# Re-timing of the table-doubling chain on the vector engine and of the table transposes, standard deviation and statistics transpose in the per-pair schedule

A Trainium2 kernel in raw Bass, reviewed for correctness before it was run.

## The reference

~~~python
import numpy as np
import jax
import jax.numpy as jnp
def _softmax(x, axis=-1):
    return jax.nn.softmax(x, axis=axis)
def _gelu(x):
    return jax.nn.gelu(x, approximate=True)
def _silu(x):
    return jax.nn.silu(x)
def _sigmoid(x):
    return jax.nn.sigmoid(x)
def _layernorm(x, axis=-1, eps=1e-05):
    m = jnp.mean(x, axis=axis, keepdims=True)
    v = jnp.var(x, axis=axis, keepdims=True)
    return (x - m) / jnp.sqrt(v + eps)
def _scatter_add(tgt, idx, src, axis=0):
    return tgt.at[idx].add(src)
def _segment_sum(src, seg, n):
    return jax.ops.segment_sum(src, seg, n)
kernel_name = 'mk_adj_resnorm_d2_adj_r2_9ab0fc'
def setup_inputs(seed: int=0):
    np.random.seed(seed)
    _w = jnp.asarray
    def _rec_inputs():
        import jax
        import jax.numpy as jnp
        _gk = jax.random.key(seed)
        x = -0.003407 + 1.001 * jax.random.normal(jax.random.fold_in(_gk, 1), (32, 256, 64), jnp.float32)
        _a = jax.random.bernoulli(jax.random.fold_in(_gk, 2), 0.0625, (32, 256, 256))
        _a = jnp.logical_or(_a, jnp.swapaxes(_a, -1, -2))
        _a = jnp.logical_or(_a, jnp.eye(256, dtype=bool))
        _af = _a.astype(jnp.float32)
        adj = _af
        return (x, adj)
    x, adj = _rec_inputs()
    def _L0_gnn_setup():
        import jax, jax.numpy as jnp
        import numpy as np
        B, N, DIN, DOUT = (8, 128, 64, 64)
        AVG_D_LOG = 4.86
        EPS = 1e-05
        NEG_BIG = 1000000000.0
        N_AGG, N_SCALE = (4, 3)
        def _pna_forward(x, adj, W_pre, b_pre, W_post, b_post):
            n = adj.shape[1]
            h_i = jnp.broadcast_to(x[:, :, None, :], (x.shape[0], n, n, x.shape[-1]))
            h_j = jnp.broadcast_to(x[:, None, :, :], (x.shape[0], n, n, x.shape[-1]))
            h_cat = jnp.concatenate([h_i, h_j], axis=-1)
            h_mod = jnp.einsum('bnme,ed->bnmd', h_cat, W_pre) + b_pre
            deg = adj.sum(-1)
            deg_safe = jnp.maximum(deg, 1.0)[..., None]
            mask = (adj > 0)[..., None]
            s1 = jnp.einsum('bnm,bnmd->bnd', adj, h_mod)
            mean = s1 / deg_safe
            s2 = jnp.einsum('bnm,bnmd->bnd', adj, h_mod * h_mod)
            var = jax.nn.relu(s2 / deg_safe - mean * mean)
            std = jnp.sqrt(var + EPS)
            mx = jnp.max(jnp.where(mask, h_mod, -NEG_BIG), axis=2)
            mn = jnp.min(jnp.where(mask, h_mod, NEG_BIG), axis=2)
            m = jnp.concatenate([mean, mx, mn, std], axis=-1)
            log_deg = jnp.log(deg + 1.0)[..., None]
            amp = m * (log_deg / AVG_D_LOG)
            att = m * (AVG_D_LOG / jnp.maximum(log_deg, EPS))
            m_all = jnp.concatenate([m, amp, att], axis=-1)
            m_cat = jnp.concatenate([x, m_all], axis=-1)
            return jnp.einsum('bne,ed->bnd', m_cat, W_post) + b_post
        key = jax.random.key(seed)
        k1, k2, k3, k4, k5, k6 = jax.random.split(key, 6)
        inp = jax.random.normal(k1, (B, N, DIN), dtype=jnp.float32)
        adj = jax.random.randint(k2, (B, N, N), 0, 2).astype(jnp.float32)
        W_pre = jax.random.normal(k3, (2 * DIN, DIN), dtype=jnp.float32) / np.sqrt(2 * DIN)
        b_pre = jnp.zeros((DIN,), dtype=jnp.float32)
        post_in = (N_AGG * N_SCALE + 1) * DIN
        W_post = jax.random.normal(k4, (post_in, DOUT), dtype=jnp.float32) / np.sqrt(post_in)
        b_post = jnp.zeros((DOUT,), dtype=jnp.float32)
        return {'input': inp, 'adj': adj, 'W_pre': W_pre, 'b_pre': b_pre, 'W_post': W_post, 'b_post': b_post}
    _L0_gnn_all = _L0_gnn_setup()
    _L0_gnn_in = {k: v for k, v in _L0_gnn_all.items() if k in ('W_pre', 'b_pre', 'W_post', 'b_post')}
    del _L0_gnn_all
    def _L1_gnn_setup():
        import jax, jax.numpy as jnp
        import numpy as np
        B, N, H = (4, 2048, 64)
        key = jax.random.key(seed)
        ks = jax.random.split(key, 12)
        s = 1.0 / np.sqrt(H)
        h = jax.random.normal(ks[0], (B, N, H), dtype=jnp.float32)
        A = jax.random.uniform(ks[1], (B, N, N), dtype=jnp.float32)
        W1 = jax.random.normal(ks[2], (H, H), dtype=jnp.float32) * s
        b1 = jnp.zeros((H,), dtype=jnp.float32)
        W2 = jax.random.normal(ks[3], (H, H), dtype=jnp.float32) * s
        b2 = jnp.zeros((H,), dtype=jnp.float32)
        W_ih = jax.random.normal(ks[4], (3 * H, H), dtype=jnp.float32) * s
        b_ih = jnp.zeros((3 * H,), dtype=jnp.float32)
        W_hh = jax.random.normal(ks[5], (3 * H, H), dtype=jnp.float32) * s
        b_hh = jnp.zeros((3 * H,), dtype=jnp.float32)
        return {'h': h, 'A': A, 'W1': W1, 'b1': b1, 'W2': W2, 'b2': b2, 'W_ih': W_ih, 'b_ih': b_ih, 'W_hh': W_hh, 'b_hh': b_hh}
    _L1_gnn_all = _L1_gnn_setup()
    _L1_gnn_in = {k: v for k, v in _L1_gnn_all.items() if k in ('W1', 'b1', 'W2', 'b2', 'W_ih', 'b_ih', 'W_hh', 'b_hh')}
    del _L1_gnn_all
    return {'x': x, 'adj': adj, 'L0_gnn_W_pre': _L0_gnn_in['W_pre'], 'L0_gnn_b_pre': _L0_gnn_in['b_pre'], 'L0_gnn_W_post': _L0_gnn_in['W_post'], 'L0_gnn_b_post': _L0_gnn_in['b_post'], 'L1_gnn_W1': _L1_gnn_in['W1'], 'L1_gnn_b1': _L1_gnn_in['b1'], 'L1_gnn_W2': _L1_gnn_in['W2'], 'L1_gnn_b2': _L1_gnn_in['b2'], 'L1_gnn_W_ih': _L1_gnn_in['W_ih'], 'L1_gnn_b_ih': _L1_gnn_in['b_ih'], 'L1_gnn_W_hh': _L1_gnn_in['W_hh'], 'L1_gnn_b_hh': _L1_gnn_in['b_hh']}
def reference(x, adj, L0_gnn_W_pre, L0_gnn_b_pre, L0_gnn_W_post, L0_gnn_b_post, L1_gnn_W1, L1_gnn_b1, L1_gnn_W2, L1_gnn_b2, L1_gnn_W_ih, L1_gnn_b_ih, L1_gnn_W_hh, L1_gnn_b_hh):
    import jax
    import jax.numpy as jnp
    def _L0_gnn_ref(input, adj, W_pre, b_pre, W_post, b_post):
        import jax, jax.numpy as jnp
        import numpy as np
        B, N, DIN, DOUT = (8, 128, 64, 64)
        AVG_D_LOG = 4.86
        EPS = 1e-05
        NEG_BIG = 1000000000.0
        N_AGG, N_SCALE = (4, 3)
        def _pna_forward(x, adj, W_pre, b_pre, W_post, b_post):
            n = adj.shape[1]
            h_i = jnp.broadcast_to(x[:, :, None, :], (x.shape[0], n, n, x.shape[-1]))
            h_j = jnp.broadcast_to(x[:, None, :, :], (x.shape[0], n, n, x.shape[-1]))
            h_cat = jnp.concatenate([h_i, h_j], axis=-1)
            h_mod = jnp.einsum('bnme,ed->bnmd', h_cat, W_pre) + b_pre
            deg = adj.sum(-1)
            deg_safe = jnp.maximum(deg, 1.0)[..., None]
            mask = (adj > 0)[..., None]
            s1 = jnp.einsum('bnm,bnmd->bnd', adj, h_mod)
            mean = s1 / deg_safe
            s2 = jnp.einsum('bnm,bnmd->bnd', adj, h_mod * h_mod)
            var = jax.nn.relu(s2 / deg_safe - mean * mean)
            std = jnp.sqrt(var + EPS)
            mx = jnp.max(jnp.where(mask, h_mod, -NEG_BIG), axis=2)
            mn = jnp.min(jnp.where(mask, h_mod, NEG_BIG), axis=2)
            m = jnp.concatenate([mean, mx, mn, std], axis=-1)
            log_deg = jnp.log(deg + 1.0)[..., None]
            amp = m * (log_deg / AVG_D_LOG)
            att = m * (AVG_D_LOG / jnp.maximum(log_deg, EPS))
            m_all = jnp.concatenate([m, amp, att], axis=-1)
            m_cat = jnp.concatenate([x, m_all], axis=-1)
            return jnp.einsum('bne,ed->bnd', m_cat, W_post) + b_post
        return _pna_forward(input, adj, W_pre, b_pre, W_post, b_post)
    def _L1_gnn_ref(h, A, W1, b1, W2, b2, W_ih, b_ih, W_hh, b_hh):
        import jax, jax.numpy as jnp
        import numpy as np
        B, N, H = (4, 2048, 64)
        m = jax.nn.relu(jnp.einsum('bnh,hk->bnk', h, W1) + b1)
        m = jax.nn.relu(jnp.einsum('bnh,hk->bnk', m, W2) + b2)
        msg = jax.nn.relu(jnp.einsum('bij,bjh->bih', A, m))
        gi = jnp.einsum('bnh,gh->bng', msg, W_ih) + b_ih
        gh = jnp.einsum('bnh,gh->bng', h, W_hh) + b_hh
        i_r, i_z, i_n = jnp.split(gi, 3, axis=-1)
        h_r, h_z, h_n = jnp.split(gh, 3, axis=-1)
        r = jax.nn.sigmoid(i_r + h_r)
        z = jax.nn.sigmoid(i_z + h_z)
        n = jnp.tanh(i_n + r * h_n)
        return (1.0 - z) * n + z * h
    x = _layernorm(x + _L0_gnn_ref(x, adj, L0_gnn_W_pre, L0_gnn_b_pre, L0_gnn_W_post, L0_gnn_b_post), axis=-1)
    x = _layernorm(x + _L1_gnn_ref(x, adj, L1_gnn_W1, L1_gnn_b1, L1_gnn_W2, L1_gnn_b2, L1_gnn_W_ih, L1_gnn_b_ih, L1_gnn_W_hh, L1_gnn_b_hh), axis=-1)
    return x
_drawn_inputs = setup_inputs
def setup_inputs(seed=0):
    import zlib
    import numpy as np
    out = dict(_drawn_inputs(seed))
    spreads = {'L0_gnn_b_pre': (0.0, 0.1),
     'L0_gnn_b_post': (0.0, 0.1),
     'L1_gnn_b1': (0.0, 0.1),
     'L1_gnn_b2': (0.0, 0.1),
     'L1_gnn_b_ih': (0.0, 0.684),
     'L1_gnn_b_hh': (0.0, 0.8)}
    factors = {}
    for name, (base, spread) in spreads.items():
        noise = np.random.default_rng([zlib.crc32(name.encode()), seed]).standard_normal(out[name].shape)
        drawn = base * np.exp(spread * noise) if base else spread * noise
        out[name] = jnp.asarray(drawn.astype(out[name].dtype))
    for name, factor in factors.items():
        out[name] = (out[name] * factor).astype(out[name].dtype)
    return out
~~~

## The kernel before

This version passed the check below.

Parts that the change does not touch are left out, as marked.

~~~python
from contextlib import ExitStack
import numpy as np
import concourse.bass as bass
from concourse import mybir
from concourse.alu_op_type import AluOpType as ALU
F32 = mybir.dt.float32
BF16 = mybir.dt.bfloat16
ACT = mybir.ActivationFunctionType
AX_X = mybir.AxisListType.X
B, N, D = 32, 256, 64
P = 128
H = N // P
T = B * H
GS = 5
PAT = 1 << GS
PARTS = 3
KR = PARTS * PAT
GT = 4
NT = 13
NG = NT * GT
TA = 8
NEG = -1.0e9
EPS = 1e-5
AVG = 4.86
SPANS = [g for g in range(NG) if GS * g < P <= GS * g + GS - 1]
NPAIR = B // 2
TB = 2 * H
def match_blocks():
    blocks = []
    for g in range(NG):
        for half in range(H):
            if any(half * P <= m < (half + 1) * P for m in range(GS * g, min(GS * g + GS, N))):
                blocks.append((g, half))
    return blocks
BLOCKS = match_blocks()
def match_constants():
    w = np.zeros((P, len(BLOCKS), KR), np.float32)
    for i, (g, half) in enumerate(BLOCKS):
        for j in range(GS):
            m = GS * g + j - half * P
            if 0 <= m < P and GS * g + j < N:
                for r in range(KR):
                    w[m, i, r] = 1.0 if (r % PAT) >> j & 1 else -1.0
    bias = np.array([[1.0 - bin(r % PAT).count("1")] for r in range(KR)], np.float32)
    return w, bias
PROLOGUE = 12
FULL = 2 * (NT + 8) + 6
def pair_flags(j):
    return (j > 0, j < NPAIR - 1) if isinstance(j, int) else (True, True)
def pair_steps(j):
    before, more = pair_flags(j)
    s = [[[] for _ in range(NT)] for _ in range(2)]
    for b in range(2):
        for t in range(NT - 1):
            s[b][t].append(("M", t + 1))
        if b == 0 or more:
            s[b][NT - 1].append(("M0", 0))
            s[b][1].insert(0, ("AT", 0))
            s[b][6].insert(0, ("SQ", 0))
            s[b][10].append(("STD", 0))
            s[b][11].append(("MST", 0))
        if b == 1 or before:
            s[b][2].insert(0, ("U", 0))
        if more:
            s[b][3].insert(0, ("XT", 0))
            s[b][4].insert(0, ("V", 0))
            s[b][8].insert(0, ("TPA", 0))
            s[b][9].insert(0, ("TPB", 0))
    if before:
        s[1][0].insert(0, ("HT", 0))
        s[1][1].insert(0, ("M1", 0))
        s[1][3].insert(0, ("M2", 0))
        s[1][9].insert(0, ("MSG", 0))
        s[1][11].append(("GA", 0))
        s[1][12].append(("GB", 0))
    return s
def pool_base(j):
    if not isinstance(j, int):
        return j * FULL + (pool_base(1) - FULL)
    if j == 0:
        return PROLOGUE
    return pool_base(j - 1) + sum(1 for g in pair_steps(j - 1) for t in g for name, _ in t if name != "STD")
def pool_order(j):
    base = pool_base(j)
    parity = (base if isinstance(j, int) else pool_base(1) + FULL * 3) % 2
    at, order, where = 0, [], {}
    for b, graph in enumerate(pair_steps(j)):
        order.append([])
        for tile in graph:
            row = []
            for name, t in tile:
                if name == "STD":
                    row.append((name, t, None, None))
                    continue
                row.append((name, t, base + at, (parity + at) % 2))
                where[(b, name, t)] = base + at
                at += 1
            order[b].append(row)
    where[(0, "M", 0)] = base - 1
    where[(1, "M", 0)] = where[(0, "M0", 0)]
    return order, where
END = pool_base(NPAIR)
def build(nc, x, adj, w_pre, b_pre, w_post, b_post, w1, b1, w2, b2, w_ih, b_ih, w_hh, b_hh,
          ident_c, match_c, mbias_c, out):
    ctx = ExitStack()
    with ctx:
        def sb(name, shape, dt=F32):
            return ctx.enter_context(nc.sbuf_tensor(name, shape, dt))
        def sem(name):
            return ctx.enter_context(nc.semaphore(name))
        ident = sb("ident", [P, P])
        match = sb("match", [P, len(BLOCKS), KR], BF16)
        mbias = sb("mbias", [KR, 1])
        eps_col = sb("eps_col", [P, 1])
        m_half = sb("m_half", [P, TB])
        ones_col = sb("ones_col", [P, 1], BF16)
        wc_pm = sb("wc_pm", [D, 2 * D])
        w_tok = sb("w_tok", [D + 1, 2 * D])
        w_ext = sb("w_ext", [P, 3 * D])
        w_ms = sb("w_ms", [P, 3 * D])
        w_sum = sb("w_sum", [D, 3 * D])
        w_x = sb("w_x", [D + 1, 3 * D])
        wa_t = sb("wa_t", [D, D + 1])
        w1_s = sb("w1_s", [P, D])
        b1_s = sb("b1_s", [D, 1])
        w2_s = sb("w2_s", [D + 1, D])
        w_gru = sb("w_gru", [P, 4 * D])
        gru_raw = sb("gru_raw", [96, 2, 2, D])
        b_gru = sb("b_gru", [1, 4 * D])
        b_res = sb("b_res", [1, 2, 4 * D])
        b_row = sb("b_row", [1, PARTS, 4 * D], BF16)
        b_parts = sb("b_parts", [PARTS, 4 * D], BF16)
        ones_p = sb("ones_p", [PARTS, P], BF16)
# ... lines 134 to 144 left out
        x_u = sb("x_u", [D + 1, N])
        c_val = sb("c_val", [P, NG * GS])
        c_sq = [sb(f"c_sq{i}", [P, H, 2 * D]) for i in range(2)]
        a_tok = [sb(f"a_tok{i}", [P, H, D]) for i in range(2)]
# ... lines 149 to 192 left out
        main_ps = [ctx.enter_context(nc.psum_tensor(f"main_ps{i}", [P, 1024], F32)) for i in range(2)]
        pool_ps = [ctx.enter_context(nc.psum_tensor(f"pool_ps{i}", [P, 1024], F32)) for i in range(2)]
# ... lines 195 to 204 left out
        emptied = sem("emptied")
        c_ready = sem("c_ready")
        selected = sem("selected")
        folded = sem("folded")
# ... lines 209 to 217 left out
        STATS, SPLITS = 8, 4
        ZD = GT * PARTS * 16
        G_PRE = 10
# ... lines 221 to 227 left out
        V_H, V_O, G_H, G_O, A_H, A_O = 11, 8, 5, 4, 2, 2
        block = ctx.enter_context(nc.Block())
        N_CONSTS = 16 * (1 + 6 + 15 + 6 + 4)
# ... lines 231 to 233 left out
        def _(sp):
# ... lines 235 to 262 left out
            def lay_table(k, b, first=False):
                sp.wait_ge(split, (k + 1) * SPLITS)
                sp.nop(nofuse=True)
                if not first:
                    sp.wait_ge(selected, (k - 1) * NT)
                    sp.nop(nofuse=True)
                for q in range(GT):
                    for part in range(PARTS):
                        sp.dma_start(sel[b][PAT * part:PAT * (part + 1), q, :],
                                     tab_p[PAT * q:PAT * (q + 1), part, :]).then_inc(sel_ld[b], 16)
            def keep_adj(g, b, k):
                sp.wait_ge(emptied, k + 1)
                sp.nop(nofuse=True)
                sp.dma_start(adjt_all[:, bass.ds(g, 1), :].rearrange("p a n -> p (a n)"),
                             adj_tb[b][:].rearrange("p h n -> p (h n)")).then_inc(adj_kept, 16)
            def keep_x(b, k):
                sp.wait_ge(emptied, k + 1)
                sp.nop(nofuse=True)
                sp.dma_start(x_d[b][:], x_t[:]).then_inc(x_kept, 16)
            def lay_x(g, b, k):
                if k is not None:
                    sp.wait_ge(emptied, k + 1)
                    sp.nop(nofuse=True)
                sp.wait_ge(x_kept, g * 16 + 16)
                sp.nop(nofuse=True)
                sp.dma_start(x_u[:], x_d[b][:]).then_inc(xu_s, 16)
                sp.wait_ge(xu_s, g * 16 + 16)
                sp.nop(nofuse=True)
            def load_adj(g, b):
                sp.dma_start(adj_in[b][:], adj[bass.ds(g, 1)].rearrange("a (h p) m -> p (a h) m", p=P)
# ... lines 293 to 297 left out
            def store(q):
                sp.wait_ge(v_o, q * V_O + V_O)
                sp.nop(nofuse=True)
                sp.dma_start(tiles[:, bass.ds(q * TB, TB), :], y_out[:]).then_inc(out_st, 16)
            def pair(j):
                _, where = pool_order(j)
                before, more = pair_flags(j)
                for b in range(2):
                    g = j * 2 + b
                    if b == 0 or more:
                        keep_adj(g + 1, 1 - b, where[(b, "AT", 0)])
                    lay_x(g, b, where.get((b, "U", 0)))
                    if more:
                        keep_x(b, where[(b, "XT", 0)])
                    if b == 0 or more:
                        lay_table(g + 1, 1 - b, first=isinstance(j, int) and g == 0)
                    if more:
                        load_adj(g + 2, b)
                    if b == 0 and more or b == 1 and (not isinstance(j, int) or j < NPAIR - 2):
                        load_x(g + 3, 1 - b)
                    if b == 0 and (not isinstance(j, int) or j > 1):
                        store(j - 2)
            sp.dma_start(adj_in[1][:], adj[1].rearrange("(h p) m -> p h m", p=P)).then_inc(adj_ld[1], 16)
# ... lines 321 to 324 left out
            for part in range(PARTS):
                sp.dma_start(b_parts[part:part + 1, :], b_row[:, part, :]).then_inc(bias_ld, 16)
            lay_table(0, 0, first=True)
            keep_adj(0, 0, 8)
            pair(0)
# ... lines 330 to 338 left out
        def _(pe):
            def slot_free(k):
                if not (isinstance(k, int) and k < 2):
                    pe.wait_ge(emptied, k - 1)
            def adj_transpose(b, loads, k, s):
                pe.wait_ge(adj_ld[b], loads * 16)
                slot_free(k)
                for half in range(H):
                    for nh in range(H):
                        o = pool_ps[s][:, half * N + nh * P:half * N + (nh + 1) * P]
                        i = pe.transpose(o, adj_in[b][:, nh, half * P:(half + 1) * P], ident[:])
                        if half == H - 1 and nh == H - 1:
                            i.then_inc(filled, 1)
            def neighbour_sums(b, k, s, k_at):
# ... lines 353 to 370 left out
            def x_transpose(b, loads, k, s):
                pe.wait_ge(x_ld[b], loads * 16)
                slot_free(k)
                pe.nop(nofuse=True)
                for nh in range(H):
                    i = pe.transpose(pool_ps[s][0:D, nh * P:(nh + 1) * P], x_tok[b][:, nh, :], ident[:])
                i.then_inc(filled, 1)
            def values(k, s, k_xt):
                pe.wait_ge(emptied, k_xt + 1)
                slot_free(k)
                pe.matmul(pool_ps[s][:, 0:N], wc_pm[:], x_t[0:D, :], start=True, stop=True)
                for nh in range(H):
                    i = pe.matmul(pool_ps[s][:, 512 + nh * 2 * D:512 + (nh + 1) * 2 * D],
                                  x_t[:, nh * P:(nh + 1) * P], w_tok[:], start=True, stop=True)
                i.then_inc(filled, 1)
            def table_transpose(g, k, s, t0, t1):
                pe.wait_ge(tabled, g * GS + GS)
                slot_free(k)
                for t in range(t0, t1):
# ... lines 390 to 400 left out
            def select_tile(j, b, t, k_m):
                if t == 0:
                    pe.wait_ge(sel_ld[b], (j + 1) * ZD)
                pe.wait_ge(emptied, k_m + 1)
                if not (isinstance(j, int) and j == 0 and b == 0 and t < 2):
                    pe.wait_ge(folded, (j * 2 + b) * NT + (t - 1))
                s = (b + t) % 2
                for q in range(GT):
                    i = pe.matmul(main_ps[s][:, q * N:(q + 1) * N], sel[b][:, q, t * P:(t + 1) * P],
                                  onehot[s][:, q * N:(q + 1) * N], start=True, stop=True)
                i.then_inc(selected, 1)
            def post(g, b, k, s):
# ... lines 413 to 415 left out
                for nh in range(H):
                    o = pool_ps[s][:, nh * 512:nh * 512 + 3 * D]
                    r = slice(nh * P, (nh + 1) * P)
                    pe.matmul(o, ext_r[:, r], w_ext[:], start=True, stop=False)
                    pe.matmul(o, ms_t[b][:, r], w_ms[:], start=False, stop=False)
                    i = pe.matmul(o, x_u[:, r], w_x[:], start=False, stop=True)
                i.then_inc(filled, 1)
            def h_transpose(q, k, s):
                pe.wait_ge(v_h, q * V_H + V_H)
                slot_free(k)
                pe.nop(nofuse=True)
                for t in range(TB):
                    i = pe.transpose(pool_ps[s][0:D, t * P:(t + 1) * P], h[:, t, :], ident[:])
                i.then_inc(filled, 1)
            def m1_product(k, s, k_ht):
                pe.wait_ge(emptied, k_ht + 1)
                slot_free(k)
                pe.nop(nofuse=True)
                pe.matmul(pool_ps[s][0:D, 0:TB * P], w1_s[D:P, :], mh[D:P, :], start=True, stop=True
                          ).then_inc(filled, 1)
            def m2_product(k, s, k_m1):
                pe.wait_ge(emptied, k_m1 + 1)
                slot_free(k)
                for t in range(TB):
                    i = pe.matmul(pool_ps[s][:, t * D:(t + 1) * D], m1_t[:, t * P:(t + 1) * P], w2_s[:],
                                  start=True, stop=True)
                i.then_inc(filled, 1)
            def message(q, k, s):
# ... lines 444 to 446 left out
                for b in range(2):
                    for half in range(H):
                        for part in range(PARTS):
                            i = pe.matmul(pool_ps[s][0:D, b * N:(b + 1) * N], m2_p[part][:, b * H + half, :],
                                          adjt_all[:, bass.ds(q * 2 + b, 1), half * N:(half + 1) * N]
                                          .rearrange("p a n -> p (a n)"),
                                          start=(half == 0 and part == 0), stop=(half == H - 1 and part == PARTS - 1))
                i.then_inc(filled, 1)
            def gates(k, s, k_msg, t0):
                pe.wait_ge(emptied, k_msg + 1)
                slot_free(k)
                for t in range(2):
                    o = pool_ps[s][:, t * 4 * D:(t + 1) * 4 * D]
                    pe.matmul(o, mh[:, (t0 + t) * P:(t0 + t + 1) * P], w_gru[:], start=True, stop=False)
                    i = pe.matmul(o, ones_p[:], b_parts[:], start=False, stop=True)
                i.then_inc(filled, 1)
            def pair(j):
                order, where = pool_order(j)
                for b in range(2):
                    g = j * 2 + b
                    for t in range(NT):
                        for name, arg, k, s in order[b][t]:
# ... lines 469 to 474 left out
                            elif name == "SQ":
                                neighbour_sums(1 - b, k, s, where[(b, "AT", 0)])
                            elif name == "MST":
                                ms_transpose(g + 1, k, s)
                            elif name == "XT":
                                x_transpose(b, j + 2, k, s)
                            elif name == "V":
                                values(k, s, where[(b, "XT", 0)])
                            elif name == "TPA":
                                table_transpose(g + 2, k, s, 0, TA)
                            elif name == "TPB":
                                table_transpose(g + 2, k, s, TA, NT)
                            elif name == "U":
# ... lines 488 to 510 left out
            pe.wait_ge(a_pre, 1)
            pe.matmul(main_ps[0][0:D + 1, 0:3 * D], wa_t[:], w_sum[:], start=True, stop=True).then_inc(t_pre, 1)
            pe.wait_ge(v_pre, 4)
            for g in range(2):
# ... lines 515 to 537 left out
        def _(act):
# ... lines 539 to 542 left out
            def adj_out(g, b, k, s):
                ready(k)
                copy(adj_tf[:].rearrange("p h n -> p (h n)"), pool_ps[s][:, 0:H * N])
                if not (isinstance(g, int) and g < 2):
                    act.wait_ge(adj_kept, (g - 1) * 16)
                copy(adj_tb[b][:].rearrange("p h n -> p (h n)"), pool_ps[s][:, 0:H * N]).then_inc(emptied, 1)
# ... lines 549 to 563 left out
            def values_out(g, b, k, s):
                ready(k)
                if not (isinstance(g, int) and g < 1):
                    act.wait_ge(tabled, g * GS)
                copy(c_val[:, 0:N], pool_ps[s][:, 0:N]).then_inc(c_ready, 1)
                tok = pool_ps[s][:, 512:512 + H * 2 * D].rearrange("p (h n) -> p h n", h=H)
                copy(c_sq[b][:, :, 0:D], tok[:, :, 0:D])
# ... lines 571 to 576 left out
            def onehots(j, b, t, k, s):
                ready(k)
                if not (isinstance(j, int) and j == 0 and b == 0 and t < 2):
                    act.wait_ge(selected, (j * 2 + b) * NT + (t - 1))
                act.activation(onehot[(b + t) % 2][:], pool_ps[s][0:KR, :], ACT.Relu,
# ... lines 582 to 622 left out
            def pair(j):
# ... lines 624 to 626 left out
                for b in range(2):
                    g = j * 2 + b
                    for t in range(NT):
                        if b == 0 and t == 3:
                            if before2:
                                new_state(j - 2)
                            if before:
                                log_degree(j - 1)
                        if b == 0 and t == 9 and before2:
                            squares_o(j - 2)
                        if b == 0 and t == 10 and before:
                            squares_h(j - 1)
                        for name, arg, k, s in order[b][t]:
# ... lines 640 to 645 left out
                            elif name == "SQ":
                                sums_out(g + 1, k, s)
                            elif name == "STD":
                                std_out(g + 1)
                            elif name == "MST":
                                ms_out(1 - b, k, s)
                            elif name == "XT":
                                x_out(g + 2, k, s)
                            elif name == "V":
                                values_out(g + 2, b, k, s)
                            elif name == "TPA":
                                table_out(g + 2, k, s, 0, TA)
                            elif name == "TPB":
                                table_out(g + 2, k, s, TA, NT)
                            elif name == "U":
                                post_out(1 - b, k, s, j - 1 if b == 1 and before else None)
                            elif name == "HT":
                                h_out(j - 1, k, s)
                            elif name == "M1":
                                m1_out(k, s)
                            elif name == "M2":
                                m2_out(k, s)
                            elif name == "MSG":
                                message_out(k, s)
                            elif name == "GA":
                                gates_out(k, s, 0, j - 2 if before2 else None)
                            elif name == "GB":
                                gates_out(k, s, 2, j - 2 if before2 else None)
            act.wait_ge(t_pre, 1)
            act.wait_ge(v_pre, 3)
            copy(wa_t[:], pool_ps[0][0:D, 0:D + 1])
            copy(w_gru[0:D, 0:3 * D], pool_ps[1][0:D, 0:3 * D])
            copy(w_gru[D:P, 0:2 * D], pool_ps[1][0:D, 512:512 + 2 * D])
            copy(w_gru[D:P, 3 * D:4 * D], pool_ps[1][0:D, 512 + 2 * D:512 + 3 * D]).then_inc(a_pre, 1)
            for g in range(2):
                x_out(g, 4 * g, 0)
                values_out(g, g, 4 * g + 1, 1)
                table_out(g, 4 * g + 2, 0, 0, TA)
                table_out(g, 4 * g + 3, 1, TA, NT)
            adj_out(0, 0, 8, 0)
            sums_out(0, 9, 1)
            std_out(0)
            ms_out(0, 10, 0)
            onehots(0, 0, 0, 11, 1)
            pair(0)
            pair(1)
            with act.Fori(2, NPAIR - 1) as j:
                pair(j)
            pair(NPAIR - 1)
            q, k, s = NPAIR - 1, END, END % 2
            new_state(q - 1)
            log_degree(q)
            post_out(1, k, s, None)
            squares_o(q - 1)
            squares_h(q)
            h_out(q, k + 1, 1 - s)
            m1_out(k + 2, s)
            m2_out(k + 3, 1 - s)
            message_out(k + 4, s)
            gates_out(k + 5, 1 - s, 0, q - 1)
            gates_out(k + 6, s, 2, q - 1)
            new_state(q)
            squares_o(q)
        @block.vector
        def _(dve):
            def fold(j, b, t):
                g = j * 2 + b
                dve.wait_ge(selected, g * NT + (t + 1))
                if t == 0:
                    dve.wait_ge(ext_done, g * 2)
                    dve.tensor_copy(ext[:], main_ps[b % 2][:]).then_inc(folded, 1)
                else:
                    dve.wait_ge(folded, g * NT + t)
                    dve.tensor_tensor(ext[:], main_ps[(b + t) % 2][:], ext[:], ALU.max).then_inc(folded, 1)
            def extrema(j, b):
                g = j * 2 + b
                dve.wait_ge(folded, g * NT + NT)
                if not (isinstance(j, int) and j == 0 and b == 0):
                    dve.wait_ge(emptied, pool_order(j)[1][(b, "U", 0)] + 1)
                dve.tensor_tensor(ext[:, 0:2 * N], ext[:, 0:2 * N], ext[:, 2 * N:4 * N], ALU.max).then_inc(ext_done, 1)
                dve.wait_ge(ext_done, g * 2 + 1)
                dve.tensor_tensor(ext_r[:], ext[:, 0:N], ext[:, N:2 * N], ALU.max).then_inc(ext_done, 1)
            def double(g):
                dve.wait_ge(c_ready, g + 1)
                for i in range(GS):
                    if i:
                        dve.wait_ge(tabled, g * GS + i)
                    h = 1 << i
                    v = c_val[:].rearrange("p (g i) -> p g i", i=GS)[:, :, i:i + 1].to_broadcast([P, NG, h])
                    dve.tensor_tensor(table[:, :, h:2 * h], table[:, :, 0:h], v, ALU.max).then_inc(tabled, 1)
            def reciprocal_deg(g, k):
                dve.wait_ge(emptied, k + 1)
                if not (isinstance(g, int) and g == 0):
                    dve.wait_ge(stat, g * STATS)
                dve.tensor_scalar(deg_m[:], sums[:, :, 2 * D:2 * D + 1].rearrange("p h a -> p (h a)"), 1.0, None,
                                  ALU.max).then_inc(rdeg_s, 1)
                dve.wait_ge(rdeg_s, g * 2 + 1)
                dve.reciprocal(rdeg[:], deg_m[:]).then_inc(rdeg_s, 1)
            def columns(c):
                return c.unsqueeze(2).to_broadcast([P, TB, D])
            def centre(i, done, base):
                y, st = norm[i]["y"], stats[i]
                dve.wait_ge(done, base)
                dve.tensor_reduce(st[:, 0, :], y[:], AX_X, ALU.add).then_inc(done, 1)
                dve.wait_ge(done, base + 1)
                dve.scalar_tensor_tensor(norm[i]["centred"][:], columns(st[:, 0, :]), -1.0 / D, y[:],
                                         ALU.mult, ALU.add).then_inc(done, 1)
            def variance(i, done, base, squared, squares):
                st = stats[i]
                dve.wait_ge(squared, squares)
                dve.tensor_reduce(st[:, 1, :], norm[i]["squares"][:], AX_X, ALU.add).then_inc(done, 1)
                dve.wait_ge(done, base + 1)
                dve.tensor_scalar(st[:, 2, :], st[:, 1, :], 1.0 / D, EPS, ALU.mult, ALU.add).then_inc(done, 1)
            def first_layer(q, step, k_u=None):
                base = q * V_H
                if step == 0:
                    dve.wait_ge(a_h, q * A_H + 1)
                    dve.tensor_scalar(amp[:], log_deg[:], 1.0 / AVG, None, ALU.mult).then_inc(v_h, 1)
                    dve.tensor_scalar(log_c[:], log_deg[:], EPS, 1.0 / AVG, ALU.max, ALU.mult).then_inc(v_h, 1)
                    dve.wait_ge(v_h, base + 2)
                    dve.reciprocal(att[:], log_c[:]).then_inc(v_h, 1)
                elif step == 1:
                    dve.wait_ge(emptied, k_u + 1)
                    dve.wait_ge(v_h, base + 1)
                    dve.tensor_tensor(u_amp[:], u_p[:, :, D:2 * D], columns(amp[:]), ALU.mult).then_inc(v_h, 1)
                elif step == 2:
                    dve.wait_ge(v_h, base + 4)
                    dve.tensor_tensor(y_part[:], u_p[:, :, 0:D], u_amp[:], ALU.add).then_inc(v_h, 1)
                elif step == 3:
                    dve.wait_ge(g_h, q * G_H + 1)
                    dve.wait_ge(v_h, base + 5)
                    dve.tensor_tensor(norm[0]["y"][:], y_part[:], u_att[:], ALU.add).then_inc(v_h, 1)
                elif step == 4:
                    centre(0, v_h, base + 6)
                elif step == 5:
                    variance(0, v_h, base + 8, a_h, q * A_H + 2)
                elif step == 6:
                    dve.wait_ge(g_h, q * G_H + 2)
                    dve.tensor_tensor(h[:], norm[0]["centred"][:], columns(stats[0][:, 3, :]),
                                      ALU.mult).then_inc(v_h, 1)
            def second_layer(q, step, k_g=None):
                base = q * V_O
                if step == 0:
                    dve.wait_ge(emptied, k_g + 1)
                    dve.tensor_tensor(r_h[:], n_parts[:, :, D:2 * D], rz[:, :, 0:D], ALU.mult).then_inc(v_o, 1)
                elif step == 1:
                    dve.wait_ge(v_o, base + 1)
                    dve.tensor_tensor(n_arg[:], n_parts[:, :, 0:D], r_h[:], ALU.add).then_inc(v_o, 1)
                elif step == 2:
                    dve.wait_ge(g_o, q * G_O + 3)
                    dve.tensor_tensor(norm[1]["y"][:], z_part[:], h_plus_n[:], ALU.add).then_inc(v_o, 1)
                elif step == 3:
                    centre(1, v_o, base + 3)
                elif step == 4:
                    variance(1, v_o, base + 5, a_o, q * A_O + 2)
                elif step == 5:
                    dve.wait_ge(g_o, q * G_O + 4)
                    if not (isinstance(q, int) and q == 0):
                        dve.wait_ge(out_st, q * 16)
                    dve.tensor_tensor(y_out[:], norm[1]["centred"][:], columns(stats[1][:, 3, :]),
                                      ALU.mult).then_inc(v_o, 1)
            FIRST_AT = {3: 0, 4: 1, 5: 2, 6: 3, 8: 4, 10: 5, 12: 6}
            SECOND_AT = {0: 0, 1: 1, 6: 2, 7: 3, 9: 4, 11: 5}
            def pair(j):
                _, where = pool_order(j)
                before, more = pair_flags(j)
                before2 = not isinstance(j, int) or j > 1
                for b in range(2):
                    for t in range(NT):
                        fold(j, b, t)
                        if b == 0 and before2 and t in SECOND_AT:
                            second_layer(j - 2, SECOND_AT[t], pool_base(j) - 1)
                        if b == 0 and before and t in FIRST_AT:
                            first_layer(j - 1, FIRST_AT[t], where[(0, "U", 0)])
                        if t == 5 and more:
                            double(j * 2 + (b + 2))
                        if t == 7 and (b == 0 or more):
                            reciprocal_deg(j * 2 + (b + 1), where[(b, "SQ", 0)])
                    extrema(j, b)
            dve.memset(w_tok[D:D + 1, 0:D], 0.0)
            dve.memset(w_x[:], 0.0).then_inc(v_pre, 1)
            dve.memset(w_gru[:], 0.0).then_inc(v_pre, 1)
            dve.memset(c_val[:, N:], NEG)
            for rows in (x_t[D:D + 1, :], m1_t[D:D + 1, :], ones_col[:], ones_p[:], one[:]):
                dve.memset(rows, 1.0)
            dve.memset(m_half[:], -0.5)
            dve.memset(zero[:], 0.0)
            dve.memset(eps_col[:], EPS)
            dve.memset(table[:, :, 0:1], NEG).then_inc(v_pre, 1)
            dve.wait_ge(v_pre, 3)
            dve.wait_ge(t_pre, 2)
            dve.wait_ge(g_pre, G_PRE)
            dve.tensor_tensor(w_x[:], main_ps[0][0:D + 1, 0:3 * D], w_x[:], ALU.add).then_inc(v_pre, 1)
            double(0)
            double(1)
            reciprocal_deg(0, 9)
            pair(0)
            pair(1)
            with dve.Fori(2, NPAIR - 1) as j:
                pair(j)
            pair(NPAIR - 1)
            q = NPAIR - 1
            for step in range(6):
                second_layer(q - 1, step, END - 1)
            for step in range(7):
                first_layer(q, step, END)
            for step in range(6):
                second_layer(q, step, END + 6)
        @block.gpsimd
        def _(pool):
            def statistics(g, b):
                base = g * STATS
                pool.wait_ge(rdeg_s, g * 2 + 2)
                r = rdeg[:].unsqueeze(2).to_broadcast([P, H, 2 * D])
                deg = sums[:, :, 2 * D:2 * D + 1].rearrange("p h a -> p (h a)")
                pool.tensor_tensor(mq[:], sums[:, :, 0:2 * D], r, ALU.mult).then_inc(stat, 1)
                pool.tensor_tensor(rho[:], deg, rdeg[:], ALU.mult).then_inc(stat, 1)
                pool.wait_ge(stat, base + 1)
                pool.tensor_tensor(m_sq[:], mq[:, :, 0:D], mq[:, :, 0:D], ALU.mult).then_inc(stat, 1)
                pool.wait_ge(stat, base + 3)
                pool.tensor_tensor(var[:], mq[:, :, D:2 * D], m_sq[:], ALU.subtract).then_inc(stat, 1)
                pool.wait_ge(stat, base + 4)
                pool.nop(nofuse=True)
                pool.tensor_scalar(var_c[:], var[:], 0.0, None, ALU.max).then_inc(stat, 1)
                pool.tensor_tensor(rho_a[:], a_tok[b][:], rho[:].unsqueeze(2).to_broadcast([P, H, D]),
                                   ALU.mult).then_inc(stat, 1)
                pool.wait_ge(stat, base + 6)
                pool.tensor_tensor(m_s[:, :, 0:D], rho_a[:], mq[:, :, 0:D], ALU.add).then_inc(stat, 1)
                pool.tensor_copy(deg_all[:, bass.ds(g * H, H)], deg).then_inc(stat, 1)
            def as_sum(o, i, z):
                return pool.tensor_tensor(o, i, z, ALU.add)
            zero_row = zero[:].to_broadcast([P, NT * P])
            def split_first(g, b, loads_before, k):
                pool.wait_ge(emptied, k + 1)
                if loads_before is not None:
                    pool.wait_ge(sel_ld[1 - b], loads_before * ZD)
                as_sum(tab_p[:, 0, :], tab_t[:], zero_row).then_inc(split, 1)
                pool.wait_ge(split, g * SPLITS + 1)
                pool.tensor_tensor(tab_r[:], tab_t[:], tab_p[:, 0, :], ALU.subtract).then_inc(split, 1)
            def split_second(g):
                pool.wait_ge(split, g * SPLITS + 2)
                as_sum(tab_p[:, 1, :], tab_r[:], zero_row).then_inc(split, 1)
                pool.wait_ge(split, g * SPLITS + 3)
                pool.tensor_tensor(tab_p[:, 2, :], tab_r[:], tab_p[:, 1, :], ALU.subtract).then_inc(split, 1)
            def root(i, o, done):
                pool.tensor_tensor(stats[i][:, 3, :], stats[i][:, 2, :], m_half[:], ALU.pow).then_inc(done, 1)
            def scaled_by_att(q, k_u):
                pool.wait_ge(v_h, q * V_H + 3)
                pool.wait_ge(emptied, k_u + 1)
                pool.tensor_tensor(u_att[:], u_p[:, :, 2 * D:3 * D], att[:].unsqueeze(2).to_broadcast([P, TB, D]),
                                   ALU.mult).then_inc(g_h, 1)
            def first_root(q):
                pool.wait_ge(v_h, q * V_H + 10)
                root(0, None, g_h)
            def split_m2(q, k):
                pool.wait_ge(emptied, k + 1)
                pool.tensor_tensor(m2_r[:], m2[:], m2_p[0][:], ALU.subtract).then_inc(g_h, 1)
                pool.wait_ge(g_h, q * G_H + 3)
                as_sum(m2_p[1][:], m2_r[:], zero[:].unsqueeze(2).to_broadcast([P, TB, D])).then_inc(g_h, 1)
                pool.wait_ge(g_h, q * G_H + 4)
# ... lines 906 to 915 left out
            def pair(j):
                _, where = pool_order(j)
                before, more = pair_flags(j)
                before2 = not isinstance(j, int) or j > 1
                if before2:
# ... lines 921 to 927 left out
                if before:
                    first_root(j - 1)
                if more:
                    split_first(j * 2 + 2, 0, j + 1, where[(0, "TPB", 0)])
                    split_second(j * 2 + 2)
                if before:
                    split_m2(j - 1, where[(1, "M2", 0)])
                if more:
                    statistics(j * 2 + 2, 0)
                    split_first(j * 2 + 3, 1, j + 2, where[(1, "TPB", 0)])
            pool.wait_ge(consts_in, N_CONSTS)
            pool.tensor_scalar(wc_pm[:, D:2 * D], wc_pm[:, 0:D], -1.0, None, ALU.mult).then_inc(g_pre, 1)
# ... lines 940 to 975 left out
def kernel(x, adj, L0_gnn_W_pre, L0_gnn_b_pre, L0_gnn_W_post, L0_gnn_b_post, L1_gnn_W1, L1_gnn_b1,
# ... lines 977 to 989 left out
    for name, a in given + constants:
        a = np.ascontiguousarray(a)
        arrays[f"in_{name}"] = a
        args.append(nc.dram_tensor(f"in_{name}", a.shape, mybir.dt.from_np(a.dtype), kind="ExternalInput").ap())
    out = nc.dram_tensor("out", (B, N, D), F32, kind="ExternalOutput").ap()
# ... lines 995 to 998 left out
~~~

## The change

The vector engine used to run all five doubling steps of the next table back to back at tile 5, which delayed the fold of the following tile. The change issues one step per tile, at tiles 4 to 8, between the folds. The two table transposes, the standard deviation and the statistics transpose each move one tile later, so that they still follow their inputs. Slot numbers and wait values continue to come from `pair_steps`, so every engine sees the same new order.

~~~diff
--- before.py
+++ after.py
@@ -56,17 +56,17 @@
         if b == 0 or more:
             s[b][NT - 1].append(("M0", 0))
             s[b][1].insert(0, ("AT", 0))
             s[b][6].insert(0, ("SQ", 0))
-            s[b][10].append(("STD", 0))
-            s[b][11].append(("MST", 0))
+            s[b][11].append(("STD", 0))
+            s[b][12].append(("MST", 0))
         if b == 1 or before:
             s[b][2].insert(0, ("U", 0))
         if more:
             s[b][3].insert(0, ("XT", 0))
             s[b][4].insert(0, ("V", 0))
-            s[b][8].insert(0, ("TPA", 0))
-            s[b][9].insert(0, ("TPB", 0))
+            s[b][9].insert(0, ("TPA", 0))
+            s[b][10].insert(0, ("TPB", 0))
     if before:
         s[1][0].insert(0, ("HT", 0))
         s[1][1].insert(0, ("M1", 0))
         s[1][3].insert(0, ("M2", 0))
@@ -724,11 +724,12 @@
                     dve.wait_ge(emptied, pool_order(j)[1][(b, "U", 0)] + 1)
                 dve.tensor_tensor(ext[:, 0:2 * N], ext[:, 0:2 * N], ext[:, 2 * N:4 * N], ALU.max).then_inc(ext_done, 1)
                 dve.wait_ge(ext_done, g * 2 + 1)
                 dve.tensor_tensor(ext_r[:], ext[:, 0:N], ext[:, N:2 * N], ALU.max).then_inc(ext_done, 1)
-            def double(g):
-                dve.wait_ge(c_ready, g + 1)
-                for i in range(GS):
+            def double(g, i):
+                if i == 0:
+                    dve.wait_ge(c_ready, g + 1)
+                if True:
                     if i:
                         dve.wait_ge(tabled, g * GS + i)
                     h = 1 << i
                     v = c_val[:].rearrange("p (g i) -> p g i", i=GS)[:, :, i:i + 1].to_broadcast([P, NG, h])
@@ -803,8 +804,9 @@
                     if not (isinstance(q, int) and q == 0):
                         dve.wait_ge(out_st, q * 16)
                     dve.tensor_tensor(y_out[:], norm[1]["centred"][:], columns(stats[1][:, 3, :]),
                                       ALU.mult).then_inc(v_o, 1)
+            DOUBLE_AT = 4
             FIRST_AT = {3: 0, 4: 1, 5: 2, 6: 3, 8: 4, 10: 5, 12: 6}
             SECOND_AT = {0: 0, 1: 1, 6: 2, 7: 3, 9: 4, 11: 5}
             def pair(j):
                 _, where = pool_order(j)
@@ -816,10 +818,10 @@
                         if b == 0 and before2 and t in SECOND_AT:
                             second_layer(j - 2, SECOND_AT[t], pool_base(j) - 1)
                         if b == 0 and before and t in FIRST_AT:
                             first_layer(j - 1, FIRST_AT[t], where[(0, "U", 0)])
-                        if t == 5 and more:
-                            double(j * 2 + (b + 2))
+                        if DOUBLE_AT <= t < DOUBLE_AT + GS and more:
+                            double(j * 2 + (b + 2), t - DOUBLE_AT)
                         if t == 7 and (b == 0 or more):
                             reciprocal_deg(j * 2 + (b + 1), where[(b, "SQ", 0)])
                     extrema(j, b)
             dve.memset(w_tok[D:D + 1, 0:D], 0.0)
@@ -835,10 +837,11 @@
             dve.wait_ge(v_pre, 3)
             dve.wait_ge(t_pre, 2)
             dve.wait_ge(g_pre, G_PRE)
             dve.tensor_tensor(w_x[:], main_ps[0][0:D + 1, 0:3 * D], w_x[:], ALU.add).then_inc(v_pre, 1)
-            double(0)
-            double(1)
+            for g in range(2):
+                for i in range(GS):
+                    double(g, i)
             reciprocal_deg(0, 9)
             pair(0)
             pair(1)
             with dve.Fori(2, NPAIR - 1) as j:
~~~

## The check

The check is the build for the chip, then a run in the instruction-level simulator with its race detector on. The run must end, and the outputs must be finite and agree with the reference within bounds. The ways it can end:

A. it passes
B. a data race: two accesses to the same memory (SBUF, PSUM or DRAM) that nothing orders, a PSUM bank conflict among them
C. a semaphore race: a wait that different increments can meet, or an increment or clear that is not ordered with a wait and can change what the wait sees
D. deadlock or hang: instructions wait on each other for ever, whether the build finds the cycle, the simulator stops, or the run times out
E. NaN or inf turns up in an output or on the way
F. wrong values: finite, but they differ from the reference by more than the check allows
G. a read of memory that was never written or still holds another tile's data, or an access out of bounds
H. the build refuses the kernel: no space, an operand or instruction that the hardware rules do not allow, or a check of the builder such as low-precision accumulation
I. the chip stops the program with an error

## The review, before the run

**Order of pool items.** `pool_base`, `pool_order` and `where` derive from `pair_steps`, and no item is added or dropped. A full pair still has 2·21 + 6 = 48 items, equal to `FULL`. The bases stay 12, 53, 101, and parity is unchanged. `slot_free` waits `emptied >= k - 1`, which holds for any order.

**End of a graph (checked hardest).** Row 12 was `[M0]` or `[M0, GB]` in every graph but the last, where it was `[GB]`. It is now `[M0, MST]` or `[M0, MST, GB]`, and still `[GB]` in the last graph.
- `where[(0, "M", 0)] = base - 1` no longer names M0 for pair 1. It names MST, with k = 52 while M0 is 51, so the wait is only stricter. In later pairs it already named GB.
- PE issues all these items before `select_tile(0)`, and none of them needs that selection.
- `second_layer(..., pool_base(j) - 1)` and `END - 1` name GB only if it is last. GB is appended after the loop over `b`, so it is.

**Doubling against the transposes (least trusted).** TPA waits `tabled >= g*GS + GS`. The fifth step now runs at DVE tile 8, after `fold(8)`, which needs `select_tile(8)`.
- In the PE loop, `for t` leads straight into the row loop, so the selection follows its row. Row 9 therefore comes after `select_tile(8)`, and there is no cycle. TPA left in row 8 would have closed one.
- The other DVE work at tiles 4 to 8 waits on earlier events, among them U from row 2, `g_h` from the att scaling, and SQ from row 6.

**Start of the doubling.** Step 0 at tile 4 waits `c_ready >= g + 1`. V is in row 4, ahead of `select_tile(4)`. It needs XT from row 3 and `tabled >= g*GS`, which the previous graph completed at its tile 8. `fold(3)` precedes the wait, so `select_tile(5)` is not held back either.

**`table` and `c_val`.**
- DVE overwrites `table` only after `c_ready`. ACT raises that in `values_out`, after draining the previous TPB in program order, so PE has finished reading.
- ACT rewrites `c_val` only after all five steps of the previous graph.
- The Trainium skill's VectorE page says the pipeline drain does not make a same-engine read-after-write safe. Each step after the first keeps `dve.wait_ge(tabled, g * GS + i)`.
- Counts are 5 per graph: 10 in the prologue and 10 per pair with `more`, giving 160 for 32 graphs.

**`tab_t`, `tab_p`, `sel`.** `split_first` takes its k from `where[(b, "TPB", 0)]`, so it follows TPB to row 10. The table for graph g+2 still has all of graph g+1 in which to be split and loaded. The waits on `split`, `sel_ld` and `selected` do not close a loop with row 10.

**`m_s`, `var_c`, `ms_t`.**
- STD in row 11 stays before MST in row 12 on the scalar engine.
- The next `statistics` needs `rdeg_s`, which needs the next graph's SQ in `emptied`. That count already includes MST, so `m_s` and `var_c` are not overwritten early.
- `ms_t[1-b]` is last read by U in row 2 of the same graph and next read two graphs later. `a_tok[b]` is rewritten in row 4, still after MST.

**ACT side work.** `squares_o` at tile 9 needs the centring at DVE tile 7. `squares_h` at tile 10 needs the centring at DVE tile 8. DVE needs their results at tiles 9 and 10. ACT passes TPA before `squares_h`, and of the DVE tiles TPA needs none later than tile 8.

**Row 9 of b = 1.** It is `[MSG, TPA, M10]`. MSG needs `split_m2`, which depends on M2 in row 3 and on the split of b = 0's table.

**Edges.** The last pair has `more` false, so it has no doubling, TPA or TPB. Its MST for graph 31 remains in b = 0. The prologue calls `double(g, i)` in the old order.

Shapes, dtypes, written regions and arithmetic are unchanged. The bodies of `ms_transpose`, `std_out`, `sums_out` and `table_out` are hidden. Only a wait there tied to the old row numbers could break, and the visible waits take `g` or `k`.

Chances: A 91, B 3, C 1, D 3, E 0, F 1, G 1, H 0, I 0.

Forecast: A.

## The result

The version passed the check.

## Which parts matter

Each of these was run through the same check:

- the change without its part at lines 60 to 61 (from `s[b][10].append(("STD", 0))`) of the kernel before: passed the check
- the change without its part at lines 67 to 68 (from `s[b][8].insert(0, ("TPA", 0))`) of the kernel before: deadlocked ("DeadlockException: Deadlock detected! / simulate(): machine quiescent with 5 timeline(s) still parked — deadlock: /   core 0 I-145: parked on SemWait { wait: SyncWait { sync_type: semaphore, id: 113, ant_name: Some("emptied"), wait_mode: sem_ge_imm, wait_value: Some(34), wait_reg: None }, receive_overhead_ns: 0 }")

## Why

**Transposes against the doubling.** This place carries the version, and a run left out decides it. With TPA and TPB kept in rows 8 and 9, the check deadlocked.

The cycle can be counted in pair 0, graph `b = 0`.
- The prologue doubles graphs 0 and 1, so `tabled` stands at 10.
- The pair doubles graph 2, and TPA for it waits `pe.wait_ge(tabled, g * GS + GS)`, which is 15.
- The fifth step is issued by `double(j * 2 + (b + 2), t - DOUBLE_AT)` at t = 8. In the vector engine's code it stands behind `fold(j, b, t)` of the same tile.
- That fold waits `selected` >= 9, which the ninth `select_tile`, tile 8, raises.

On the tensor engine the row items come first and the tile's selection after them. With TPA in row 8, the waiter TPA stands ahead of `select_tile` for tile 8. The vector engine waits at fold 8 for that selection, and its fifth step stands behind the fold. Neither can move.

In row 9, TPA stands after `select_tile` for tile 8, so fold 8 and the fifth step can run while TPA waits.

The part of the tensor engine's loop that places `select_tile` is left out. Had the selection preceded the row, TPA in row 8 would not have closed this cycle, so the deadlock supports the order above.

**The wait in the message.** The parked wait is on `emptied` with value 34. From base 12, the first graph has 20 items, so `("M", 1)` of the second graph is item 32 and AT is item 33. `sp.wait_ge(emptied, k + 1)` in `keep_adj` for that AT gives 34. This fits the sync engine waiting downstream of the cycle. The message names neither the engine nor the other four waits.

**A nearby slip.** `DOUBLE_AT = 5` with TPA in row 9 would put the fifth step behind fold 9 and TPA ahead of `select_tile` for tile 9, the same cycle (not run).

**Standard deviation and statistics transpose.** With STD and MST left in rows 10 and 11 the version passed. Their move is therefore not needed for this check. The move does change the end of each graph but the last: row 12 becomes M0, MST, and GB where there is one. `where[(0, "M", 0)] = base - 1` then names MST for pair 1, item 52 where M0 is 51. The wait becomes stricter, never too early. GB stays last, because it is appended after the loop over `b`, so `pool_base(j) - 1` still names it.

**Splitting the doubling.** Steps now have other vector work between them, but each step after the first keeps `dve.wait_ge(tabled, g * GS + i)`. Each step still increments once, 5 per graph and 160 in all. The first step keeps `dve.wait_ge(c_ready, g + 1)` under `if i == 0:`. V, in row 4, stands ahead of `select_tile` for tile 4, so the value comes in time for a step behind fold 4. In the prologue, where the steps run back to back, dropping a per-step wait would leave no semaphore that orders the read of the columns the step before wrote (not run).

**Reuse of `table` and `c_val`.** The scalar engine raises `c_ready` only after it drained the previous graph's TPB in program order. It rewrites `c_val` only after `act.wait_ge(tabled, g * GS)`. Spreading the steps widens the time `c_val` is live, and this wait covers it.

**What stays open.** No run leaves out the vector engine's part alone. Nothing shown measures whether the new timing is faster.

## On a chip

The pass does not show that the spread steps save time on a chip: the Trainium skill's SBUF page says a vector instruction with two SBUF inputs contends with a GpSimd instruction that reads SBUF, and each doubling step has two SBUF inputs. The skill's VectorE page says back-to-back vector instructions can read stale data without a semaphore; the code keeps a `tabled` wait on every step after the first.

## The review in hindsight

The forecast was right. The step that decided it was placing each wait in engine order: "The fifth step now runs at DVE tile 8, after `fold(8)`, which needs `select_tile(8)`", followed by "TPA left in row 8 would have closed one." The run with the transposes left in rows 8 and 9 deadlocked, which bears that out.

The review took the order of row and selection on the tensor engine from the visible loop heads ("so the selection follows its row"), although the call itself is left out. The run with TPA and TPB left in rows 8 and 9 supports the reading.

It also checked the end of the graph carefully, and its numbers hold: M0 is 51 and MST is 52 for pair 1. It did not separate the moves that are needed from those that are not. As far as the code is shown, STD and MST take no data from the doubling steps, and the run without their move passed. This does not touch the forecast.

## What to carry to other kernels

When a chain on one engine is spread over the tiles of a software pipeline, find the tile at which its last step is now issued and which waits stand ahead of that step in its engine's code. A consumer on the engine that releases those waits must stand, in that engine's code, after the work that releases them; one row too early here was a deadlock. A parked wait in a deadlock message can be a downstream victim, so convert its value back into an item number before looking for the cycle.
